# A change to a kernel

A Trainium2 kernel in Tile for eight cores. Each change is traced through the code before it is run; then its result is given, and at the end why.

## The inputs

From the reference program:

~~~python
kernel_name = 'mk_adaln_ffn_d1_seqx_r4_00b0e8'
~~~

The reference program's inputs, by name, type and shape, before any split over the cores:

~~~text
x: bfloat16 [32, 64, 1024]
cond_128: bfloat16 [32, 128]
fside_S_0: bfloat16 [64]
L0_cond_weight: bfloat16 [64, 16, 9]
L0_cond_c_weight: bfloat16 [64, 128]
L0_ffn_W: bfloat16 [1024, 1024]
L0_ffn_b: bfloat16 [1024]
L0_ffn_A: bfloat16 [4, 8, 1024]
L0_ffn_Bm: bfloat16 [4, 1024, 8]
L0_ffn_Wr: bfloat16 [4, 1024]
~~~

## The kernel

This version passes the check below.

~~~python
import numpy as np
import ml_dtypes
import concourse.bass as bass
from concourse import mybir
from concourse.libnrt import (
    PhysicalAddress,
    get_dma_mask_from_physical,
    logical_to_physical_core_id,
)
BF = mybir.dt.bfloat16
F32 = mybir.dt.float32
ACTF = mybir.ActivationFunctionType
ALU = mybir.AluOpType
AX = mybir.AxisListType
NS = 4
C = 64
L = 1024
LB = 1032
LT = 8
GROUPS = [list(range(8))]
def input_shard_spec():
    r = ("core_a", "core_b", "hbm")
    return {"x": (r, None, None), "cond_128": (r, None)}
def kernel(tc, ins, outs):
    nc = tc.nc
    x, cond, side = ins["x"], ins["cond_128"], ins["fside_S_0"]
    cw, ccw = ins["L0_cond_weight"], ins["L0_cond_c_weight"]
    W, b, A, Bm, Wr = (ins["L0_ffn_" + k] for k in ("W", "b", "A", "Bm", "Wr"))
    out = outs[0]
    consts = np.zeros((128, 132), dtype=np.float32)
    consts[:, :128] = np.eye(128)
    for p in range(64):
        consts[p, 128 + p // 16] = 1.0
    ctab = nc.inline_tensor(consts.astype(ml_dtypes.bfloat16), name="ctab")
    with tc.tile_pool(name="sb", bufs=1) as sb, \
            tc.tile_pool(name="ps", bufs=1, space=bass.MemoryType.PSUM) as ps:
        cst = sb.tile([128, 132], BF, name="cst")
        wn = sb.tile([64, 144], BF, name="wn")
        xs = sb.tile([128, NS, LB], BF, name="xs")
        xn = sb.tile([128, 2, L], BF, name="xn")
        sm = sb.tile([128, 128], BF, name="sm")
        srow = sb.tile([1, 64], BF, name="srow")
        ga_n = sb.tile([36, L], BF, name="ga_n")
        b_n = sb.tile([128, 4, 8, 8], BF, name="b_n")
        bt = sb.tile([33, L], BF, name="bt")
        wnat = [sb.tile([128, L], BF, name=f"wnat{i}") for i in range(8)]
        nc.vector.memset(xs[0:64, :, 0:4], 0.0)
        nc.vector.memset(xs[0:64, :, 1028:1032], 0.0)
        nc.vector.memset(xs[64:128, :, 0:3], 0.0)
        nc.vector.memset(xs[64:128, :, 1027:1032], 0.0)
        nc.sync.dma_start(out=wn[:], in_=cw.rearrange("o c k -> o (c k)"))
        nc.scalar.dma_start(out=cst[:], in_=ctab[:, :])
        for n in range(NS):
            nc.sync.dma_start(out=xs[0:64, n, 4:1028], in_=x[n])
            nc.scalar.dma_start(out=xs[64:128, n, 3:1027], in_=x[n])
        nc.gpsimd.dma_start(out=sm[0:64, :], in_=ccw[:, :])
        nc.gpsimd.dma_start(out=sm[64:68, :], in_=cond[:, :])
        nc.gpsimd.dma_start(out=srow[:], in_=side.rearrange("(a c) -> a c", a=1))
        nc.gpsimd.dma_start(out=ga_n[0:32, :], in_=A.rearrange("e r i -> (e r) i"))
        nc.gpsimd.dma_start(out=ga_n[32:36, :], in_=Wr[:, :])
        for i in range(8):
            nc.sync.dma_start(out=wnat[i][:], in_=W[i * 128:(i + 1) * 128, :])
        nc.gpsimd.dma_start(out=b_n[:], in_=Bm.rearrange("e (p j) r -> p e j r", j=8))
        nc.gpsimd.dma_start(out=bt[32:33, :], in_=b.rearrange("(a c) -> a c", a=1))
        nc.gpsimd.dma_start(
            out=xn[:], in_=x.rearrange("(t n) c l -> (n c) t l", t=2))
        ident = cst[:, 0:128]
        wexp = sb.tile([64, 10, 4, 16], BF, name="wexp")
        wk = sb.tile([128, 5, 64], BF, name="wk")
        nc.vector.memset(wexp[:, 9], 0.0)
        wv = wn[:].rearrange("o (c k) -> o k c", k=9)
        mk32 = sb.tile([64, 4], F32, name="mk32")
        nc.vector.tensor_copy(mk32[:], cst[0:64, 128:132])
        for g in range(4):
            nc.vector.tensor_scalar(
                out=wexp[:, 0:9, g, :], in0=wv, scalar1=mk32[:, g:g + 1],
                scalar2=None, op0=ALU.mult)
        pw = ps.tile([128, 5, 64], BF, name="pw", tag="pt", bufs=3)
        for m in range(5):
            nc.tensor.transpose(
                pw[:, m, :],
                wexp[:, 2 * m:2 * m + 2].rearrange("o s g c -> o (s g c)"),
                cst[0:64, 0:64])
        nc.vector.tensor_copy(wk[:], pw[:])
        smT = sb.tile([128, 68], BF, name="smT")
        pm = ps.tile([128, 68], BF, name="pm", tag="pt", bufs=3)
        nc.tensor.transpose(pm[:], sm[0:68, :], cst[0:68, 0:68])
        nc.vector.tensor_copy(smT[:], pm[:])
        condb = sb.tile([128, NS, 128], BF, name="condb")
        nc.vector.tensor_copy(
            condb[:], smT[:, 64:68].unsqueeze(2).to_broadcast([128, NS, 128]))
        ones = sb.tile([1, 128], BF, name="ones")
        nc.vector.memset(ones[:], 1.0)
        pb = ps.tile([128, NS, 64], F32, name="pb", tag="pc", bufs=2)
        for n in range(NS):
            nc.tensor.matmul(pb[:, n, :], condb[:, n, :], smT[:, 0:64], start=True, stop=False)
            nc.tensor.matmul(pb[:, n, :], ones[:], srow[:], start=False, stop=True)
        beta = sb.tile([128, NS, 64], F32, name="beta")
        nc.vector.tensor_copy(beta[:], pb[:])
        yT = sb.tile([128, LT, NS, 64], BF, name="yT")
        for lp in range(LT // 2):
            pc = ps.tile([128, 2, NS, 64], F32, name="pc", tag="pc", bufs=2)
            for j in range(2):
                lt = 2 * lp + j
                for n in range(NS):
                    for m in range(5):
                        nc.tensor.matmul(
                            pc[:, j, n, :],
                            xs[:, n, lt * 128 + 2 * m:lt * 128 + 2 * m + 128],
                            wk[:, m, :], start=(m == 0), stop=(m == 4))
                nc.vector.tensor_tensor(
                    out=yT[:, lt], in0=pc[:, j], in1=beta[:], op=ALU.add)
        gaT = sb.tile([128, LT, 36], BF, name="gaT")
        pg = ps.tile([128, LT, 36], BF, name="pg", tag="pt", bufs=3)
        for lt in range(LT):
            nc.tensor.transpose(pg[:, lt, :], ga_n[:, lt * 128:(lt + 1) * 128], cst[0:36, 0:36])
        nc.vector.tensor_copy(gaT[:], pg[:])
        b_p = sb.tile([128, 8, 4, 8], BF, name="b_p")
        nc.vector.tensor_copy(b_p[:], b_n[:].rearrange("p e j r -> p j e r"))
        pbt = ps.tile([32, 8, 128], BF, name="pbt", tag="pt", bufs=3)
        for j in range(8):
            nc.tensor.transpose(
                pbt[:, j, :], b_p[:, j].rearrange("p e r -> p (e r)"), ident)
        nc.scalar.copy(
            bt[0:32, :].rearrange("k (p j) -> k j p", j=8), pbt[:])
        WT = sb.tile([128, LT, 8, 128], BF, name="WT")
        def wtrans(ot):
            pt = ps.tile([128, LT, 128], BF, name="ptw", tag="pt", bufs=3)
            for lt in range(LT):
                nc.tensor.transpose(pt[:, lt, :], wnat[ot][:, lt * 128:(lt + 1) * 128], ident)
            nc.scalar.copy(WT[:, :, ot, :], pt[:])
        wtrans(0)
        wtrans(1)
        pgt = ps.tile([128, 2, 36], F32, name="pgt", tag="pc", bufs=2)
        for t in range(2):
            for lt in range(LT):
                nc.tensor.matmul(
                    pgt[:, t, :],
                    yT[:, lt, 2 * t:2 * t + 2, :].rearrange("p n c -> p (n c)"),
                    gaT[:, lt, :], start=(lt == 0), stop=(lt == LT - 1))
        gs = sb.tile([128, 2, 36], F32, name="gs")
        nc.vector.tensor_copy(gs[:], pgt[:])
        mx = sb.tile([128, 2, 1], F32, name="mx")
        nc.vector.tensor_reduce(out=mx[:], in_=gs[:, :, 32:36], axis=AX.X, op=ALU.max)
        dl = sb.tile([128, 2, 4], F32, name="dl")
        nc.vector.tensor_tensor(
            out=dl[:], in0=gs[:, :, 32:36], in1=mx[:].to_broadcast([128, 2, 4]),
            op=ALU.subtract)
        ex = sb.tile([128, 2, 4], F32, name="ex")
        nc.scalar.activation(ex[:], dl[:], ACTF.Exp)
        sme = sb.tile([128, 2, 1], F32, name="sme")
        nc.vector.tensor_reduce(out=sme[:], in_=ex[:], axis=AX.X, op=ALU.add)
        rs = sb.tile([128, 2, 1], F32, name="rs")
        nc.vector.reciprocal(rs[:], sme[:])
        gt = sb.tile([128, 2, 4], F32, name="gt")
        nc.vector.scalar_tensor_tensor(
            out=gt[:], in0=ex[:], scalar=2.0, in1=rs[:].to_broadcast([128, 2, 4]),
            op0=ALU.mult, op1=ALU.mult)
        pr = sb.tile([128, 2, 4, 8], BF, name="pr")
        nc.vector.tensor_tensor(
            out=pr[:], in0=gs[:, :, 0:32].rearrange("p t (e r) -> p t e r", e=4),
            in1=gt[:].unsqueeze(3).to_broadcast([128, 2, 4, 8]), op=ALU.mult)
        prT = sb.tile([33, 2, 128], BF, name="prT")
        nc.vector.memset(prT[32:33], 1.0)
        ppt = ps.tile([32, 2, 128], BF, name="ppt", tag="pt", bufs=3)
        for t in range(2):
            nc.tensor.transpose(ppt[:, t, :], pr[:, t].rearrange("p e r -> p (e r)"), ident)
        nc.vector.tensor_copy(prT[0:32], ppt[:])
        osb = [[sb.tile([128, 512], BF, name=f"osb{h}{t}") for t in range(2)] for h in range(2)]
        recv = [[sb.tile([128, 8, 512], BF, name=f"rv{h}{t}") for t in range(2)] for h in range(2)]
        for h in range(2):
            for ot in range(4 * h, 4 * h + 4):
                if ot >= 2:
                    wtrans(ot)
            for t in range(2):
                po = ps.tile([128, 512], F32, name="po", tag="po", bufs=3)
                for lt in range(LT):
                    nc.tensor.matmul(
                        po[:], yT[:, lt, 2 * t:2 * t + 2, :].rearrange("p n c -> p (n c)"),
                        WT[:, lt, 4 * h:4 * h + 4, :].rearrange("p a c -> p (a c)"),
                        start=(lt == 0), stop=False)
                nc.tensor.matmul(
                    po[:], prT[:, t, :], bt[:, h * 512:(h + 1) * 512], start=False, stop=True)
                nc.vector.tensor_tensor(
                    out=osb[h][t][:], in0=po[:], in1=xn[:, t, h * 512:(h + 1) * 512], op=ALU.add)
        ov = out.rearrange("(r t n) c l -> (n c) r t l", t=2, n=2)
        flat = [(h, t) for h in range(2) for t in range(2)]
        with tc.collective(
            replica_groups=GROUPS, sems=4,
            shared_outs=[recv[h][t][:] for h, t in flat],
        ) as cc:
            for arm in tc.SwitchCoreId([mybir.EngineType.Pool, mybir.EngineType.SP], n=256):
                rank = arm.logical % 8
                if rank == 0:
                    cc.wait_entry_barrier(synchronizes=[])
                    for k, (h, t) in enumerate(flat):
                        cc.wait_inc(cc.sems[k], 80, acquire=[recv[h][t][:]])
                    for k, (h, t) in enumerate(flat):
                        nc.sync.dma_start(
                            out=ov[:, 0, t, h * 512:(h + 1) * 512], in_=osb[h][t][:])
                        nc.sync.dma_start(
                            out=ov[:, 1:8, t, h * 512:(h + 1) * 512], in_=recv[h][t][:, 1:8, :])
                    continue
                dst = logical_to_physical_core_id(
                    arm.logical - rank, arm.node_id_4, trn_type="TRN2")
                pa = PhysicalAddress.from_phys(dst)
                full = get_dma_mask_from_physical(arm.pa.phys, dst)
                for k, (h, t) in enumerate(flat):
                    cc.remote_dma(
                        recv[h][t][:, rank, :], osb[h][t][:], remote_sem=cc.sems[k],
                        pid=pa.pnc, routing_id=pa.rid, dma_engine_mask=full)
~~~

## The check

Each version is built for the chip and then run in the instruction-level simulator with its race detector on. The run must end, and the outputs must be finite and agree with the reference within bounds. A version can fail by a data race, a semaphore race, a deadlock, NaN or inf, wrong values, a read of memory that it has not written, or a refusal by the build. The simulator fills memory that was never written with NaN and refuses most reads of bytes that still belong to an earlier tile. Tile gives a tile its slot at its first write; tiles of one tag take their slots in the order in which the code first writes them, while other ready work may be reordered; a deadlock over slots is found when the kernel is built. The race detector takes semaphore waits and drains, with what follows from them, as order. Queue order serves between TensorE's matmuls and transposes, except in the row-tile case below; on another engine it does not order a compute instruction's write after an earlier compute instruction's read, whatever the distance. It also counts as data races, when nothing orders them, two engines on one PSUM bank and 32-partition quadrant, reads included; two matmuls from different row tiles of one tiling mode into one bank and quadrant; and two Pool instructions in which different Q7 cores both read or both write the same 16 partitions, the cores being counted from each operand's start partition. A wait on an engine's compute instruction covers its earlier compute instructions. Most reads of SBUF or PSUM bytes last written under another tensor's name are refused, padding included.

## Change 1, to the kernel above

~~~diff
--- before.py
+++ after.py
@@ -12,200 +12,286 @@
 ACTF = mybir.ActivationFunctionType
 ALU = mybir.AluOpType
 AX = mybir.AxisListType
-NS = 4
-C = 64
+POOL = mybir.EngineType.Pool
+SP = mybir.EngineType.SP
 L = 1024
 LB = 1032
-LT = 8
 GROUPS = [list(range(8))]
+NARM = 256
+CW = 256
 def input_shard_spec():
-    r = ("core_a", "core_b", "hbm")
-    return {"x": (r, None, None), "cond_128": (r, None)}
+    pair = ("core_a", "core_b")
+    every = ("core_a", "core_b", "hbm")
+    return {
+        "x": (pair, None, None),
+        "cond_128": (every, None),
+        "L0_ffn_W": ("hbm", None),
+        "L0_ffn_b": ("hbm",),
+        "L0_ffn_Bm": (None, "hbm", None),
+    }
+def route(arm, rank):
+    dst = logical_to_physical_core_id(
+        arm.logical - arm.logical % 8 + rank, arm.node_id_4, trn_type="TRN2")
+    pa = PhysicalAddress.from_phys(dst)
+    return dict(pid=pa.pnc, routing_id=pa.rid,
+                dma_engine_mask=get_dma_mask_from_physical(arm.pa.phys, dst))
 def kernel(tc, ins, outs):
     nc = tc.nc
     x, cond, side = ins["x"], ins["cond_128"], ins["fside_S_0"]
     cw, ccw = ins["L0_cond_weight"], ins["L0_cond_c_weight"]
     W, b, A, Bm, Wr = (ins["L0_ffn_" + k] for k in ("W", "b", "A", "Bm", "Wr"))
     out = outs[0]
-    consts = np.zeros((128, 132), dtype=np.float32)
+    consts = np.zeros((128, 164), dtype=np.float32)
     consts[:, :128] = np.eye(128)
     for p in range(64):
         consts[p, 128 + p // 16] = 1.0
+        consts[p, 132 + p % 32] = 1.0
     ctab = nc.inline_tensor(consts.astype(ml_dtypes.bfloat16), name="ctab")
     with tc.tile_pool(name="sb", bufs=1) as sb, \
             tc.tile_pool(name="ps", bufs=1, space=bass.MemoryType.PSUM) as ps:
-        cst = sb.tile([128, 132], BF, name="cst")
+        cst = sb.tile([128, 164], BF, name="cst")
         wn = sb.tile([64, 144], BF, name="wn")
-        xs = sb.tile([128, NS, LB], BF, name="xs")
-        xn = sb.tile([128, 2, L], BF, name="xn")
+        xs = [sb.tile([128, 2, LB], BF, name=f"xs{t}") for t in range(2)]
+        xr = [sb.tile([128, 2, 512], BF, name=f"xr{s}") for s in range(2)]
         sm = sb.tile([128, 128], BF, name="sm")
         srow = sb.tile([1, 64], BF, name="srow")
         ga_n = sb.tile([36, L], BF, name="ga_n")
-        b_n = sb.tile([128, 4, 8, 8], BF, name="b_n")
-        bt = sb.tile([33, L], BF, name="bt")
-        wnat = [sb.tile([128, L], BF, name=f"wnat{i}") for i in range(8)]
-        nc.vector.memset(xs[0:64, :, 0:4], 0.0)
-        nc.vector.memset(xs[0:64, :, 1028:1032], 0.0)
-        nc.vector.memset(xs[64:128, :, 0:3], 0.0)
-        nc.vector.memset(xs[64:128, :, 1027:1032], 0.0)
-        nc.sync.dma_start(out=wn[:], in_=cw.rearrange("o c k -> o (c k)"))
+        b_n = sb.tile([128, 4, 4, 8], BF, name="b_n")
+        bt = sb.tile([33, 512], BF, name="bt")
+        wnat = [sb.tile([128, 2, L], BF, name=f"wnat{i}") for i in range(2)]
+        wz = sb.tile([128, 512], BF, name="wz")
+        nc.vector.memset(wz[:], 0.0)
+        for t in range(2):
+            nc.vector.memset(xs[t][:, :, 0:4], 0.0)
+            nc.vector.memset(xs[t][:, :, 1027:1032], 0.0)
+        nc.scalar.preload_act_table(ACTF.Exp)
+        nc.scalar.dma_start(out=wn[:], in_=cw.rearrange("o c k -> o (c k)"))
         nc.scalar.dma_start(out=cst[:], in_=ctab[:, :])
-        for n in range(NS):
-            nc.sync.dma_start(out=xs[0:64, n, 4:1028], in_=x[n])
-            nc.scalar.dma_start(out=xs[64:128, n, 3:1027], in_=x[n])
+        for arm in tc.SwitchCoreId([POOL, SP], n=NARM):
+            h = arm.logical % 2
+            def load_x(eng, t, gp, s):
+                q = gp * 64 + s * 32
+                n0 = 4 * h + 2 * t
+                eng.dma_start(
+                    out=xs[t][q:q + 32, :, 4 - s:1028 - s],
+                    in_=x[n0:n0 + 2, gp * 32:gp * 32 + 32, :].rearrange("n c l -> c n l"))
+            def load_w(i):
+                nc.sync.dma_start(
+                    out=wnat[i][:],
+                    in_=W[i * 256:(i + 1) * 256, :].rearrange("(a p) l -> p a l", p=128))
+            load_x(nc.sync, 0, 0, 0)
+            load_x(nc.gpsimd, 0, 1, 0)
+            load_x(nc.sync, 0, 0, 1)
+            load_x(nc.gpsimd, 0, 1, 1)
+            load_w(0)
+            load_x(nc.sync, 1, 0, 0)
+            load_x(nc.gpsimd, 1, 1, 0)
+            load_x(nc.sync, 1, 0, 1)
+            load_x(nc.gpsimd, 1, 1, 1)
+            load_w(1)
+            for s in range(2):
+                g = h ^ s
+                nc.sync.dma_start(
+                    out=xr[s][:],
+                    in_=x[4 * g:4 * g + 4, :, h * 512:(h + 1) * 512]
+                    .rearrange("(t n) c l -> (n c) t l", t=2))
         nc.gpsimd.dma_start(out=sm[0:64, :], in_=ccw[:, :])
         nc.gpsimd.dma_start(out=sm[64:68, :], in_=cond[:, :])
         nc.gpsimd.dma_start(out=srow[:], in_=side.rearrange("(a c) -> a c", a=1))
         nc.gpsimd.dma_start(out=ga_n[0:32, :], in_=A.rearrange("e r i -> (e r) i"))
         nc.gpsimd.dma_start(out=ga_n[32:36, :], in_=Wr[:, :])
-        for i in range(8):
-            nc.sync.dma_start(out=wnat[i][:], in_=W[i * 128:(i + 1) * 128, :])
-        nc.gpsimd.dma_start(out=b_n[:], in_=Bm.rearrange("e (p j) r -> p e j r", j=8))
+        nc.gpsimd.dma_start(out=b_n[:], in_=Bm.rearrange("e (p j) r -> p e j r", j=4))
         nc.gpsimd.dma_start(out=bt[32:33, :], in_=b.rearrange("(a c) -> a c", a=1))
-        nc.gpsimd.dma_start(
-            out=xn[:], in_=x.rearrange("(t n) c l -> (n c) t l", t=2))
         ident = cst[:, 0:128]
-        wexp = sb.tile([64, 10, 4, 16], BF, name="wexp")
-        wk = sb.tile([128, 5, 64], BF, name="wk")
-        nc.vector.memset(wexp[:, 9], 0.0)
+        pwarm = ps.tile([128, 512], F32, name="pwarm", tag="po", bufs=2)
+        for i in range(7):
+            nc.tensor.matmul(pwarm[:], wz[:, 0:128], wz[:], start=True, stop=True)
+        wexp = sb.tile([64, 2, 11, 32], BF, name="wexp")
+        mk32 = sb.tile([64, 4], F32, name="mk32")
+        nc.vector.memset(wexp[:, :, 0], 0.0)
+        nc.vector.memset(wexp[:, :, 10], 0.0)
+        nc.vector.tensor_copy(mk32[:], cst[0:64, 128:132])
         wv = wn[:].rearrange("o (c k) -> o k c", k=9)
-        mk32 = sb.tile([64, 4], F32, name="mk32")
-        nc.vector.tensor_copy(mk32[:], cst[0:64, 128:132])
         for g in range(4):
-            nc.vector.tensor_scalar(
-                out=wexp[:, 0:9, g, :], in0=wv, scalar1=mk32[:, g:g + 1],
-                scalar2=None, op0=ALU.mult)
-        pw = ps.tile([128, 5, 64], BF, name="pw", tag="pt", bufs=3)
-        for m in range(5):
-            nc.tensor.transpose(
-                pw[:, m, :],
-                wexp[:, 2 * m:2 * m + 2].rearrange("o s g c -> o (s g c)"),
-                cst[0:64, 0:64])
-        nc.vector.tensor_copy(wk[:], pw[:])
+            dst = wexp[:, g // 2, 1:10, (g % 2) * 16:(g % 2) * 16 + 16]
+            if g % 2 == 0:
+                nc.vector.tensor_scalar(
+                    out=dst, in0=wv, scalar1=mk32[:, g:g + 1], scalar2=None, op0=ALU.mult)
+            else:
+                nc.scalar.activation(dst, wv, ACTF.Copy, scale=mk32[:, g:g + 1])
+        pw = ps.tile([128, 10, 32], F32, name="pw", tag="pt", bufs=2)
+        for gp in range(2):
+            for d in range(10):
+                nc.tensor.matmul(
+                    pw[gp * 64:gp * 64 + 64, d, :],
+                    wexp[:, gp, d:d + 2, :].rearrange("o s c -> o (s c)"),
+                    cst[0:64, 132:164], start=True, stop=True)
+        t2 = sb.tile([128, 6, 4, 32], BF, name="t2")
+        for r in range(4):
+            m0 = r // 2
+            d0 = 1 - r % 2
+            src = pw[:, d0:d0 + 9:2, :]
+            if r % 2 == 0:
+                nc.vector.tensor_copy(t2[:, m0:m0 + 5, r, :], src)
+            else:
+                nc.scalar.copy(t2[:, m0:m0 + 5, r, :], src)
         smT = sb.tile([128, 68], BF, name="smT")
-        pm = ps.tile([128, 68], BF, name="pm", tag="pt", bufs=3)
+        pm = ps.tile([128, 68], BF, name="pm", tag="pt", bufs=2)
         nc.tensor.transpose(pm[:], sm[0:68, :], cst[0:68, 0:68])
         nc.vector.tensor_copy(smT[:], pm[:])
-        condb = sb.tile([128, NS, 128], BF, name="condb")
+        condb = sb.tile([128, 4, 128], BF, name="condb")
         nc.vector.tensor_copy(
-            condb[:], smT[:, 64:68].unsqueeze(2).to_broadcast([128, NS, 128]))
+            condb[:], smT[:, 64:68].unsqueeze(2).to_broadcast([128, 4, 128]))
         ones = sb.tile([1, 128], BF, name="ones")
         nc.vector.memset(ones[:], 1.0)
-        pb = ps.tile([128, NS, 64], F32, name="pb", tag="pc", bufs=2)
-        for n in range(NS):
+        pb = ps.tile([128, 4, 64], F32, name="pb", tag="pt", bufs=2)
+        for n in range(4):
             nc.tensor.matmul(pb[:, n, :], condb[:, n, :], smT[:, 0:64], start=True, stop=False)
             nc.tensor.matmul(pb[:, n, :], ones[:], srow[:], start=False, stop=True)
-        beta = sb.tile([128, NS, 64], F32, name="beta")
-        nc.vector.tensor_copy(beta[:], pb[:])
-        yT = sb.tile([128, LT, NS, 64], BF, name="yT")
-        for lp in range(LT // 2):
-            pc = ps.tile([128, 2, NS, 64], F32, name="pc", tag="pc", bufs=2)
-            for j in range(2):
-                lt = 2 * lp + j
-                for n in range(NS):
-                    for m in range(5):
-                        nc.tensor.matmul(
-                            pc[:, j, n, :],
-                            xs[:, n, lt * 128 + 2 * m:lt * 128 + 2 * m + 128],
-                            wk[:, m, :], start=(m == 0), stop=(m == 4))
-                nc.vector.tensor_tensor(
-                    out=yT[:, lt], in0=pc[:, j], in1=beta[:], op=ALU.add)
-        gaT = sb.tile([128, LT, 36], BF, name="gaT")
-        pg = ps.tile([128, LT, 36], BF, name="pg", tag="pt", bufs=3)
-        for lt in range(LT):
-            nc.tensor.transpose(pg[:, lt, :], ga_n[:, lt * 128:(lt + 1) * 128], cst[0:36, 0:36])
-        nc.vector.tensor_copy(gaT[:], pg[:])
-        b_p = sb.tile([128, 8, 4, 8], BF, name="b_p")
-        nc.vector.tensor_copy(b_p[:], b_n[:].rearrange("p e j r -> p j e r"))
-        pbt = ps.tile([32, 8, 128], BF, name="pbt", tag="pt", bufs=3)
-        for j in range(8):
-            nc.tensor.transpose(
-                pbt[:, j, :], b_p[:, j].rearrange("p e r -> p (e r)"), ident)
-        nc.scalar.copy(
-            bt[0:32, :].rearrange("k (p j) -> k j p", j=8), pbt[:])
-        WT = sb.tile([128, LT, 8, 128], BF, name="WT")
+        beta = sb.tile([128, 4, 2, 32], F32, name="beta")
+        nc.vector.tensor_copy(beta[:].rearrange("p n g c -> p n (g c)"), pb[:])
+        yT = [sb.tile([128, 8, 2, 2, 32], BF, name=f"yT{t}") for t in range(2)]
+        yS = [sb.tile([128, 8, 128], BF, name=f"yS{t}") for t in range(2)]
+        prT = [sb.tile([33, 128], BF, name=f"prT{t}") for t in range(2)]
+        prS = [sb.tile([33, 128], BF, name=f"prS{t}") for t in range(2)]
+        for t in range(2):
+            nc.vector.memset(prT[t][32:33], 1.0)
+            nc.vector.memset(prS[t][32:33], 1.0)
+        gaT = sb.tile([128, 8, 36], BF, name="gaT")
+        WT = sb.tile([128, 8, 4, 128], BF, name="WT")
+        NCH = 512 // CW
+        recv = [sb.tile([128, 8, CW], BF, name=f"rv{k}") for k in range(4 * NCH)]
+        def conv(t):
+            for hh in range(2):
+                pc = [ps.tile([128, 4, 2, 32], F32, name=f"pc{gp}", tag=f"pc{gp}", bufs=2)
+                      for gp in range(2)]
+                for n in range(2):
+                    for m in (1, 2, 3, 4, 0, 5):
+                        for gp in range(2):
+                            r0, r1 = (0, 2) if m == 0 else (2, 4) if m == 5 else (0, 4)
+                            o = 512 * hh + 2 * m
+                            nc.tensor.matmul(
+                                pc[gp][:, r0:r1, n, :],
+                                xs[t][gp * 64:gp * 64 + 64, n, o:o + 509:4],
+                                t2[gp * 64:gp * 64 + 64, m, r0:r1, :],
+                                start=(m == 1), stop=(m == 5), skip_group_check=True)
+                for gp in range(2):
+                    nc.vector.tensor_tensor(
+                        out=yT[t][:, 4 * hh:4 * hh + 4, :, gp, :], in0=pc[gp][:],
+                        in1=beta[:, 2 * t:2 * t + 2, gp, :].unsqueeze(1)
+                        .to_broadcast([128, 4, 2, 32]),
+                        op=ALU.add)
+        def pos(kt):
+            o = 512 * (kt // 4) + kt % 4
+            return slice(o, o + 509, 4)
         def wtrans(ot):
-            pt = ps.tile([128, LT, 128], BF, name="ptw", tag="pt", bufs=3)
-            for lt in range(LT):
-                nc.tensor.transpose(pt[:, lt, :], wnat[ot][:, lt * 128:(lt + 1) * 128], ident)
+            pt = ps.tile([128, 8, 128], BF, name="ptw", tag="pt", bufs=2)
+            for kt in range(8):
+                nc.tensor.transpose(pt[:, kt, :], wnat[ot // 2][:, ot % 2, pos(kt)], ident)
             nc.scalar.copy(WT[:, :, ot, :], pt[:])
-        wtrans(0)
-        wtrans(1)
-        pgt = ps.tile([128, 2, 36], F32, name="pgt", tag="pc", bufs=2)
-        for t in range(2):
-            for lt in range(LT):
+        def lora_weights():
+            pg = ps.tile([128, 8, 36], BF, name="pg", tag="pt", bufs=2)
+            for kt in range(8):
+                nc.tensor.transpose(pg[:, kt, :], ga_n[:, pos(kt)], cst[0:36, 0:36])
+            nc.vector.tensor_copy(gaT[:], pg[:])
+            b_p = sb.tile([128, 4, 4, 8], BF, name="b_p")
+            nc.gpsimd.tensor_copy(b_p[:], b_n[:].rearrange("p e j r -> p j e r"))
+            pbt = ps.tile([32, 4, 128], BF, name="pbt", tag="pt", bufs=2)
+            for j in range(4):
+                nc.tensor.transpose(
+                    pbt[:, j, :], b_p[:, j].rearrange("p e r -> p (e r)"), ident)
+            nc.scalar.copy(bt[0:32, :].rearrange("k (p j) -> k j p", j=4), pbt[:])
+        def ycol(t, kt):
+            return yT[t][:, kt].rearrange("p n g c -> p (n g c)")
+        def gates(t):
+            pg = ps.tile([128, 36], F32, name="pgt", tag="pt", bufs=2)
+            for kt in range(8):
+                nc.tensor.matmul(pg[:], ycol(t, kt), gaT[:, kt, :], start=(kt == 0), stop=(kt == 7))
+            gs = sb.tile([128, 36], F32, name=f"gs{t}")
+            nc.vector.tensor_copy(gs[:], pg[:])
+            nmx = sb.tile([128, 1], F32, name=f"nmx{t}")
+            nc.vector.tensor_reduce(out=nmx[:], in_=gs[:, 32:36], axis=AX.X, op=ALU.max, negate=True)
+            ex = sb.tile([128, 4], F32, name=f"ex{t}")
+            sme = sb.tile([128, 1], F32, name=f"sme{t}")
+            nc.scalar.activation(ex[:], gs[:, 32:36], ACTF.Exp, bias=nmx[:], accum_out=sme[:])
+            rs = sb.tile([128, 1], F32, name=f"rs{t}")
+            nc.vector.reciprocal(rs[:], sme[:])
+            gt = sb.tile([128, 4], F32, name=f"gt{t}")
+            nc.vector.tensor_scalar(
+                out=gt[:], in0=ex[:], scalar1=rs[:], scalar2=2.0, op0=ALU.mult, op1=ALU.mult)
+            pr = sb.tile([128, 4, 8], BF, name=f"pr{t}")
+            nc.vector.tensor_tensor(
+                out=pr[:], in0=gs[:, 0:32].rearrange("p (e r) -> p e r", e=4),
+                in1=gt[:].unsqueeze(2).to_broadcast([128, 4, 8]), op=ALU.mult)
+            ppt = ps.tile([32, 128], BF, name="ppt", tag="pt", bufs=2)
+            nc.tensor.transpose(ppt[:], pr[:].rearrange("p e r -> p (e r)"), ident)
+            nc.vector.tensor_copy(prT[t][0:32], ppt[:])
+        def ffn(k):
+            tl, c = divmod(k, NCH)
+            t, s = tl // 2, tl % 2
+            po = ps.tile([128, CW], F32, name="po", tag="po", bufs=2)
+            q = CW // 128
+            for kt in range(8):
                 nc.tensor.matmul(
-                    pgt[:, t, :],
-                    yT[:, lt, 2 * t:2 * t + 2, :].rearrange("p n c -> p (n c)"),
-                    gaT[:, lt, :], start=(lt == 0), stop=(lt == LT - 1))
-        gs = sb.tile([128, 2, 36], F32, name="gs")
-        nc.vector.tensor_copy(gs[:], pgt[:])
-        mx = sb.tile([128, 2, 1], F32, name="mx")
-        nc.vector.tensor_reduce(out=mx[:], in_=gs[:, :, 32:36], axis=AX.X, op=ALU.max)
-        dl = sb.tile([128, 2, 4], F32, name="dl")
-        nc.vector.tensor_tensor(
-            out=dl[:], in0=gs[:, :, 32:36], in1=mx[:].to_broadcast([128, 2, 4]),
-            op=ALU.subtract)
-        ex = sb.tile([128, 2, 4], F32, name="ex")
-        nc.scalar.activation(ex[:], dl[:], ACTF.Exp)
-        sme = sb.tile([128, 2, 1], F32, name="sme")
-        nc.vector.tensor_reduce(out=sme[:], in_=ex[:], axis=AX.X, op=ALU.add)
-        rs = sb.tile([128, 2, 1], F32, name="rs")
-        nc.vector.reciprocal(rs[:], sme[:])
-        gt = sb.tile([128, 2, 4], F32, name="gt")
-        nc.vector.scalar_tensor_tensor(
-            out=gt[:], in0=ex[:], scalar=2.0, in1=rs[:].to_broadcast([128, 2, 4]),
-            op0=ALU.mult, op1=ALU.mult)
-        pr = sb.tile([128, 2, 4, 8], BF, name="pr")
-        nc.vector.tensor_tensor(
-            out=pr[:], in0=gs[:, :, 0:32].rearrange("p t (e r) -> p t e r", e=4),
-            in1=gt[:].unsqueeze(3).to_broadcast([128, 2, 4, 8]), op=ALU.mult)
-        prT = sb.tile([33, 2, 128], BF, name="prT")
-        nc.vector.memset(prT[32:33], 1.0)
-        ppt = ps.tile([32, 2, 128], BF, name="ppt", tag="pt", bufs=3)
-        for t in range(2):
-            nc.tensor.transpose(ppt[:, t, :], pr[:, t].rearrange("p e r -> p (e r)"), ident)
-        nc.vector.tensor_copy(prT[0:32], ppt[:])
-        osb = [[sb.tile([128, 512], BF, name=f"osb{h}{t}") for t in range(2)] for h in range(2)]
-        recv = [[sb.tile([128, 8, 512], BF, name=f"rv{h}{t}") for t in range(2)] for h in range(2)]
-        for h in range(2):
-            for ot in range(4 * h, 4 * h + 4):
-                if ot >= 2:
-                    wtrans(ot)
-            for t in range(2):
-                po = ps.tile([128, 512], F32, name="po", tag="po", bufs=3)
-                for lt in range(LT):
-                    nc.tensor.matmul(
-                        po[:], yT[:, lt, 2 * t:2 * t + 2, :].rearrange("p n c -> p (n c)"),
-                        WT[:, lt, 4 * h:4 * h + 4, :].rearrange("p a c -> p (a c)"),
-                        start=(lt == 0), stop=False)
-                nc.tensor.matmul(
-                    po[:], prT[:, t, :], bt[:, h * 512:(h + 1) * 512], start=False, stop=True)
-                nc.vector.tensor_tensor(
-                    out=osb[h][t][:], in0=po[:], in1=xn[:, t, h * 512:(h + 1) * 512], op=ALU.add)
-        ov = out.rearrange("(r t n) c l -> (n c) r t l", t=2, n=2)
-        flat = [(h, t) for h in range(2) for t in range(2)]
+                    po[:], yS[t][:, kt, :] if s else ycol(t, kt),
+                    WT[:, kt, c * q:(c + 1) * q, :].rearrange("p a c -> p (a c)"),
+                    start=(kt == 0), stop=False)
+            nc.tensor.matmul(
+                po[:], (prS if s else prT)[t][:], bt[:, c * CW:(c + 1) * CW],
+                start=False, stop=True)
+            nc.vector.tensor_tensor(
+                out=recv[k][:, 0, :], in0=po[:], in1=xr[s][:, t, c * CW:(c + 1) * CW], op=ALU.add)
+        ov = out.rearrange("(p g t n) c l -> (n c) p g t l", g=2, t=2, n=2)
         with tc.collective(
-            replica_groups=GROUPS, sems=4,
-            shared_outs=[recv[h][t][:] for h, t in flat],
+            replica_groups=GROUPS, sems=4 + 4 * NCH,
+            shared_outs=[t_[:] for t_ in (*yS, *prS, *recv)],
         ) as cc:
-            for arm in tc.SwitchCoreId([mybir.EngineType.Pool, mybir.EngineType.SP], n=256):
-                rank = arm.logical % 8
-                if rank == 0:
-                    cc.wait_entry_barrier(synchronizes=[])
-                    for k, (h, t) in enumerate(flat):
-                        cc.wait_inc(cc.sems[k], 80, acquire=[recv[h][t][:]])
-                    for k, (h, t) in enumerate(flat):
-                        nc.sync.dma_start(
-                            out=ov[:, 0, t, h * 512:(h + 1) * 512], in_=osb[h][t][:])
-                        nc.sync.dma_start(
-                            out=ov[:, 1:8, t, h * 512:(h + 1) * 512], in_=recv[h][t][:, 1:8, :])
-                    continue
-                dst = logical_to_physical_core_id(
-                    arm.logical - rank, arm.node_id_4, trn_type="TRN2")
-                pa = PhysicalAddress.from_phys(dst)
-                full = get_dma_mask_from_physical(arm.pa.phys, dst)
-                for k, (h, t) in enumerate(flat):
+            def swap(t):
+                for arm in tc.SwitchCoreId([POOL], n=NARM):
+                    to = route(arm, arm.logical % 8 ^ 1)
                     cc.remote_dma(
-                        recv[h][t][:, rank, :], osb[h][t][:], remote_sem=cc.sems[k],
-                        pid=pa.pnc, routing_id=pa.rid, dma_engine_mask=full)
+                        yS[t][:], yT[t][:].rearrange("p k n g c -> p k (n g c)"),
+                        remote_sem=cc.sems[2 * t], **to)
+                    cc.remote_dma(
+                        prS[t][0:32], prT[t][0:32], remote_sem=cc.sems[2 * t + 1], **to)
+                cc.wait_inc(cc.sems[2 * t], 16, acquire=[yS[t][:]])
+                cc.wait_inc(cc.sems[2 * t + 1], 16, acquire=[prS[t][:]])
+            def gather(ks):
+                for arm in tc.SwitchCoreId([POOL, SP], n=NARM):
+                    rank = arm.logical % 8
+                    if rank == 0:
+                        cc.wait_entry_barrier(synchronizes=[])
+                    for k in ks:
+                        tl, c = divmod(k, NCH)
+                        t, s = tl // 2, tl % 2
+                        sem = cc.sems[4 + k]
+                        if rank == 0:
+                            cc.wait_inc(sem, 80, acquire=[recv[k][:]])
+                            for h in range(2):
+                                o = h * 512 + c * CW
+                                nc.sync.dma_start(
+                                    out=ov[:, :, h ^ s, t, o:o + CW],
+                                    in_=recv[k][:, h:8:2, :])
+                        else:
+                            cc.remote_dma(
+                                recv[k][:, rank, :], recv[k][:, 0, :], remote_sem=sem,
+                                **route(arm, 0))
+            conv(0)
+            wtrans(0)
+            wtrans(1)
+            lora_weights()
+            gates(0)
+            swap(0)
+            own0 = list(range(NCH))
+            for k in own0:
+                ffn(k)
+            gather(own0)
+            conv(1)
+            wtrans(2)
+            wtrans(3)
+            gates(1)
+            swap(1)
+            rest = list(range(NCH, 4 * NCH))
+            for k in rest:
+                ffn(k)
+            gather(rest)
~~~

### Trace

1. The hunks in order.
   - Header: `NARM`, `CW = 256`, new shard specs (x per pair of cores, W, b and Bm halved by "hbm"), and a `route` helper.
   - Tiles: `xs` split by t, new `xr`, `wnat` as two tiles of [128, 2, 1024], `bt` 512 wide, `wz`.
   - Loads: those of x and W move inside a `SwitchCoreId` over POOL and SP, with `h = arm.logical % 2`.
   - Weights: `pwarm` warm-up matmuls, `wexp` with 11 slots, `pw` in F32 by matmul, `t2`.
   - PSUM tags: `po`, `pt`, `pc0`, `pc1`, two buffers each.
   - Functions: `conv`, `wtrans`, `lora_weights`, `gates`, `ffn`, `swap`, `gather`. There are 12 semaphores.
   - The final call order interleaves t=0 and t=1.

2. Loads and padding. `xs[t][q:q + 32, :, 4 - s:1028 - s]` uses q = 0, 32, 64, 96, so all 128 partitions are covered. The memsets write columns 0:4 and 1027:1032. For s=0, data fills 4:1028; for s=1, data fills 3:1027 and column 1027 stays zero. Every column 0 to 1031 is written. The overlaps at columns 3 and 1027 are write after write, and Tile tracks them. For h=1, t=1, `n0` = 6 and x has 8 rows, so the access is in bounds.

3. Is the tap arithmetic right? Slot 0 and slot 10 of `wexp` are zero and slot k+1 holds tap k, so `pw` at depth d holds tap d-1 on the s=0 rows and tap d on the s=1 rows. Output l = 512hh+4i+r needs tap 2m-r at s=0, which is d = 2m-r+1. In `t2`, r=0 gives m=i, d=1+2i, and r=3 gives m=1+i, d=2i. Both match. The slices `0:9:2` and `1:10:2` have five entries each. Cells m=0 with r=2,3 and m=5 with r=0,1 are never written, but `r0, r1` exclude them. The largest column read is 512+10+508 = 1030. This closes.

4. PSUM accumulation in `conv`. For each n the order is m = 1,2,3,4,0,5 with start at m=1. The start of n=1 clears the bank's bits, but n=0 is then complete and its data stays, since the Trainium skill's PSUM page says `first_mm` clears bits and not data. The m=0 and m=5 matmuls add to columns already set by m=1. The two gp matmuls are different row tiles (partitions 0 and 64), and they write `pc0` and `pc1`, which are separate tiles in separate banks. The `pw` matmuls share one row tile and use different column tiles. There is no conflict here.

5. Bank count: `po` 2, `pt` 2, `pc0` 2, `pc1` 2 make 8 banks. `ptw` is 8×128×2 = 2048 bytes, exactly one bank. `pwarm` is 512 fp32, also one bank. It fits.

6. Semaphores. Swap uses sems 0 to 3 and gather uses 4+k for k = 0..7, so the highest index is 11 of 12. Each is waited on once, for 16 or 80. The 80 is the count in the passing code for the seven senders through the same mask function. Those seven senders remain, one message per k. Whether a second `wait_entry_barrier` matters is not shown in the printed lines.

7. Layout of the gather. Rank 2p+h computes output columns of half h for rows of g = h^s. Core 0 writes `ov[:, :, h ^ s, t, o:o + CW]` from `recv[k][:, h:8:2, :]`, which has p = 4. `xr[s]` takes x of the same g and half. The slot `recv[k][:, 0, :]` is local and the peers write slots 1 to 7, so the bytes are disjoint.

8. `yS` and `prS` are written by the partner and acquired by `wait_inc` before the s=1 reads. Row 32 of `prS` is set by `memset(prS[t][32:33], 1.0)`. Reads of `prS[t][:]` therefore see 33 written rows.

9. Who writes `WT` before each read? `wtrans(ot)` writes `WT[:, :, ot, :]` for one ot. The call order is `conv(0)`, `wtrans(0)`, `wtrans(1)`, `lora_weights()`, `gates(0)`, `swap(0)`, then `for k in own0: ffn(k)`. With `NCH = 512 // CW` = 512 // 256 = 2, `own0` is [0, 1].
   - k=0: `divmod(0, 2)` = (0, 0), so t=0, s=0, c=0, q=2. The read is `WT[:, kt, 0:2, :]`, written by wtrans(0) and wtrans(1).
   - k=1: `divmod(1, 2)` = (0, 1), so c=1. The read is `WT[:, kt, 2:4, :]`.
   - `wtrans(2)` and `wtrans(3)` come only after `gather(own0)` and `conv(1)`.

10. Could the later writes be scheduled ahead of `ffn(1)`? Tile derives dependencies from the traced order. At the trace of `ffn(1)` no write to ot 2 or 3 exists, so no read-after-write edge is made. The later `scalar.copy` into those bytes gets a write-after-read edge behind the matmuls instead. No schedule can supply the data. `WT` already has its slot from `wtrans(0)`, so the tile itself is allocated and only half filled.

11. What do those bytes hold? The pool has `bufs=1` and every name is distinct and made once, so `WT` does not reuse an earlier tile's bytes. The second half was never written and holds the simulator's NaN fill. All eight kt matmuls of `ffn(1)` put NaN into `po`, and the vector add carries it to `recv[1][:, 0, :]`. That goes to core 0 and to `out`, columns 256:512 of each half, for t=0, s=0. For `rest`, k = 2..7, both wtrans calls are done and the reads are filled.

12. Remaining places. `b_p` is copied on Pool from SBUF to SBUF, which is legal. `gates` reads `gs` after its copy, and the negated maximum as bias gives the stable softmax. The warm-up `wz` is memset first. None of these fails earlier.

13. Weighing: one certain fault, on every core and every schedule. `ffn(1)` reads `WT` blocks 2 and 3 before `wtrans(2)` and `wtrans(3)`. The cause is a read of unwritten bytes. As the memory is fresh and filled with NaN, not owned by an earlier tile, the forecast is that it shows as NaN on the way; a report as an unwritten read is the near alternative.

Verdict before the run: it produces NaN or inf (chance of passing: 3 in 100).

### Result

The version read memory that it had not written, or went out of bounds.

~~~text
concourse.bass_interp.WorkerFailure: Worker process crashed during simulation: 1 (exit code 1), 2 (exit code 1), 3 (exit code 1), 4 (exit code 1), 5 (exit code 1), 6 (exit code 1), 7 (exit code 1), 8 (exit code 1)
Worker 1 raised RuntimeError: Attempt to read data for sbuf tensor WT_3277 (id: 36) accessed memory that's uninitialized
(The other workers' errors are in this exception's `raised`, and on stderr.)
~~~

## Trying a fix

Step 9 already found it: WT_3277 in the message is `WT`, whose blocks 2 and 3 `ffn(1)` reads as `WT[:, kt, 2:4, :]` before any write. Workers 1 to 8 all crash, since every core runs it. `wtrans(2)` and `wtrans(3)` must precede the `own0` loop.

~~~diff
--- before.py
+++ after.py
@@ -283,4 +283,6 @@
             gates(0)
             swap(0)
+            wtrans(2)
+            wtrans(3)
             own0 = list(range(NCH))
             for k in own0:
@@ -288,6 +290,4 @@
             gather(own0)
             conv(1)
-            wtrans(2)
-            wtrans(3)
             gates(1)
             swap(1)
~~~

All four blocks of `WT` are then written in traced order before `ffn(0)` and `ffn(1)`, and nothing later rewrites them. `wnat[1]` is loaded far earlier, and the `pt` tiles keep two buffers with their readers in order, so no slot deadlock arises. The remaining risk is a fault hidden behind the crash, such as the second `wait_entry_barrier` or the sixteen counts of a swap. The rest of the arithmetic checks out, so passing is likely. Chance of passing: 77 in 100.

The patched version passed the check.

The pass confirms that giving blocks 2 and 3 of `WT` a writer traced before `ffn(1)` cures the fault, in the simulator only, as the patched version was not run on a chip. The cause's "must precede the `own0` loop" is too strong: `ffn(0)` reads blocks 0:2, so they need only precede `ffn(1)`. The patch gives up tracing `ffn(0)` ahead of those transposes. The gather of `recv[1]` could never have come ahead of them, since it needs `ffn(1)`.

## Why change 1 failed

The deciding rule, from the check's text, is that a version can fail by a read of memory that it has not written. Tile takes dependencies from the traced order, so a writer traced later is held behind the reader and never supplies it. In the original kernel, the `wtrans(ot)` loop over `4 * h` to `4 * h + 3` preceded the read of those four blocks. A chip (not run) would multiply by whatever bytes lay there.

The trace in hindsight. The forecast was right about the cause, but not about the form in which it is reported. Steps 9 and 10 decided it.

Step 11 is false in "All eight kt matmuls of `ffn(1)` put NaN into `po`": the simulator refused a read of `WT`, so no NaN travelled to `recv[1]` or `out`. Step 13 repeats it with "the forecast is that it shows as NaN on the way"; the true result is the unwritten read it ranked second.

Step 6 left open whether a second `wait_entry_barrier` matters. The failing run does not test it; the patched version keeps both calls and passed, which settles it for the simulator only.

To carry over. When a reordering splits one producer loop around its consumers, list for each consumer call the exact slice it reads and check that every block of it is written by a call traced earlier. A tile that is only half filled is refused when a matmul reads the missing half.
